# Attention block with latent keys, decay, expert routing and two layer norms

A Trainium2 kernel in raw Bass, and a series of changes to it. Each change is traced through the code, then its result is given.

The kernel walks NCH half sequences ("chunks"), each as TPC tiles of four heads by 128 keys. For every tile the tensor engine writes scores into bank[0] to bank[3], the vector engine corrects the tiles that cross the diagonal, the scalar engine takes the exponential, and outputs accumulates in bank[4]. Beside each tile the engines carry numbered side products for neighbouring chunks (projections and their norms of chunk c + 2, output projection, routing and experts of chunk c - 1), counted by side_ready when written and by side_kept when read. Pool, and at the start the vector engine too, splits the projections into parts that sync stores to stack_dram and loads back per quad of heads. Every order between engines is an explicit semaphore wait, and so are most orders between dependent instructions of one engine; a flag computed from the data decides whether a slower general path runs at the end.

## The inputs

The reference program's inputs, by name, type and shape:

~~~text
L0_attn_x: float32 [4, 1024, 128]
L0_attn_Wq: float32 [128, 128]
L0_attn_Wk: float32 [128, 128]
L0_attn_Wv: float32 [128, 128]
L0_attn_Wo: float32 [128, 128]
L0_attn_W_down_kv: float32 [128, 32]
L0_attn_W_up_k: float32 [32, 128]
L0_attn_W_up_v: float32 [32, 128]
L0_ffn_w_router: float32 [128, 8]
L0_ffn_fc1_w: float32 [8, 128, 256]
L0_ffn_fc2_w: float32 [8, 128, 128]
L0_ffn_gate_w: float32 [128, 256]
L0_ffn_up_w: float32 [128, 256]
L0_ffn_down_w: float32 [256, 128]
~~~

## The kernel

This version passes the check below. Parts that the changes do not touch are left out, as marked.

~~~python
from contextlib import ExitStack
import numpy as np
import concourse.bass as bass
from concourse import mybir
F32 = mybir.dt.float32
F32R = mybir.dt.float32r
BF16 = mybir.dt.bfloat16
I32 = mybir.dt.int32
U32 = mybir.dt.uint32
ALU = mybir.AluOpType
ACT = mybir.ActivationFunctionType
AX_X = mybir.AxisListType.X
P = 128
HEADS = 16
HD = 8
CLAMP = 10000.0
DECAY_RATE = 0.01 * 0.01
EPS = 1e-5
SCORE_LIMIT = 40.0
SUM_LIMIT = 1e16
NPART = 2
def shape_constants(S, D):
# ... lines 23 to 28 left out
    lane = np.tile(np.arange(8, dtype=np.float64), (P, 4))
# ... lines 30 to 33 left out
def block_kernel(nc, x, Wq, Wk, Wv, Wo, Wd, Wuk, Wuv, Wr, fc1, fc2, gate_w, up_w, down_w,
                 decay_rows, const_pack, decay_band, out):
    B, S, D = x.shape
    L = Wd.shape[1]
    E, _, F2 = fc1.shape
    F = F2 // 2
    NT = S // P
    HALF = S // 2
    CT = HALF // P
    NCH = B * 2
    QUADS = HEADS // 4
    NQ = NCH * QUADS
    TPC = QUADS * NT
    TILES = NCH * TPC
    NE = E + gate_w.shape[1] // F
    HROWS = NPART * NPART * HD
    SCALE = float(np.float32(1.0) / (np.sqrt(np.float32(D)) + np.float32(1e-8)))
    NORM_LIMIT = (SCORE_LIMIT / SCALE) ** 2
# ... lines 52 to 54 left out
    stack_dram = nc.dram_tensor("stack_dram", (2, NCH, HEADS * HROWS, 2 * HALF), F32, kind="Internal").ap()
    raw_dram = nc.dram_tensor("raw_dram", (2, P, S), F32, kind="Internal").ap()
    with ExitStack() as ctx:
        def sb(name, shape, dt=F32):
            return ctx.enter_context(nc.sbuf_tensor(name, shape, dt))
        def sem(name):
            return ctx.enter_context(nc.semaphore(name))
# ... lines 62 to 64 left out
        V = sb("V", [P, 2, NT, HEADS, HD + 1])
# ... lines 66 to 120 left out
        ps = ctx.enter_context(nc.psum_tensor("ps", [P, 8, HALF], F32))
        bank = [ps[:, n, :] for n in range(8)]
        OUT_BANK = 4
# ... lines 124 to 137 left out
        scores_ready, diag_done, exp_done, pv_done, o_evacuated = (sem(n) for n in (
            "scores_ready", "diag_done", "exp_done", "pv_done", "o_evacuated"))
        side_ready, side_kept = sem("side_ready"), sem("side_kept")
        tanh_done = sem("tanh_done")
        var_ready, rstd_ready, xn_ready = sem("var_ready"), sem("rstd_ready"), sem("xn_ready")
        gap_ready, gexp_ready = sem("gap_ready"), sem("gexp_ready")
        part_ready, acc_ready = sem("part_ready"), sem("acc_ready")
        var2_ready, rstd2_ready, out_ready = sem("var2_ready"), sem("rstd2_ready"), sem("out_ready")
        stored = [sem("stored0"), sem("stored1")]
        test_ready = sem("test_ready")
        fast_over = sem("fast_over")
        g_x_in, g_band_in, g_raw_out, g_loaded, g_res_in, g_stored = (sem(n) for n in (
            "g_x_in", "g_band_in", "g_raw_out", "g_loaded", "g_res_in", "g_stored"))
        g_pe, g_dve, g_act, g_chain = sem("g_pe"), sem("g_dve"), sem("g_act"), sem("g_chain")
        gp_pe, gp_dve, g_pairs = sem("gp_pe"), sem("gp_dve"), sem("g_pairs_begun")
        gf_pe, gf_dve, gf_act, gf_pool = sem("gf_pe"), sem("gf_dve"), sem("gf_act"), sem("gf_pool")
        block = ctx.enter_context(nc.Block())
        KT_ORDER = (0, 4, 1, 5, 2, 6, 3, 7)
        def crossing(c, kt):
            return kt // CT == c % 2
        crossings = [0]
        for n in range(2 * TILES):
            c, kt = n // 2 // TPC, KT_ORDER[n // 2 % NT]
            crossings.append(crossings[-1] + crossing(c, kt))
        def side_names(c):
            d, p = c - 1, c + 2
            has_d, has_p = 0 <= d < NCH, p < NCH
            names = []
            if has_d:
# ... lines 167 to 203 left out
        def side_bank(name):
            return bank[SIDE0 + numbers[name] % SIDES]
        at = [0]
        def small_tile(n, *dims):
            at[0] += n
            v = small[:, at[0] - n:at[0]]
            return v.rearrange("p (c k) -> p c k", c=CT) if dims else v
# ... lines 211 to 217 left out
        def stack_rows(n, p, i):
            return stack_dram[n, p].rearrange("(h i d) s -> i h d s", h=HEADS, i=NPART * NPART)[i]
        def stage_part(n, p, i):
            a = i // NPART if n == 0 else i % NPART
            return stage[:, p % 2, n, a, :, :].rearrange("r v s -> r (v s)").bitcast(F32)
        def tok(t):
            return slice(t * P, (t + 1) * P)
        def by_tile(v):
            return v.rearrange("p (t d) -> p t d", t=CT)
        PARTS = NPART * NPART * 16
        @block.sync
        def _(sp):
            def load_x(p):
                sp.dma_start(by_tile(x_tok[:, p % 2, :]), x_half[p]).then_inc(x_loaded[p % 2], 16)
            def load_res(d):
                if d >= 2:
                    sp.wait_ge(side_kept, numbers["wo", d - 2])
                sp.dma_start(by_tile(x_res[:, d % 2, :]), x_half[d]).then_inc(res_loaded[d % 2], 16)
            def load_quad(Q):
                c, g, u = Q // QUADS, Q % QUADS, Q % 2
                rows = slice(g * P, (g + 1) * P)
                sp.dma_start(keys[:, u, :, :, :].rearrange("r h v s -> r h (v s)").bitcast(F32),
                             stack_dram[1, c // 2 * 2:c // 2 * 2 + 2, rows, :].rearrange("h r s -> r h s")).then_inc(stack_loaded[u], 16)
                sp.dma_start(queries[:, u, :, :].rearrange("r v s -> r (v s)").bitcast(F32),
                             stack_dram[0, c, rows, :]).then_inc(stack_loaded[u], 16)
            def store_parts(n, p, s):
                for i in range(NPART * NPART):
                    sp.dma_start(stack_rows(n, p, i), stage_part(n, p, i)).then_inc(s, 16)
            def wait_stored(p):
                if p >= 2:
                    sp.wait_ge(parts_stored[p % 2], (p // 2) * 2 * PARTS)
            def store_out(d):
                sp.wait_ge(out_ready, d + 1)
                sp.dma_start(out_half[d], by_tile(outb[:, d % 2, :])).then_inc(stored[d % 2], 16)
            sp.dma_start(cpk[:, :], const_pack).then_inc(s_pack, 16)
            load_x(0)
            load_x(1)
            sp.dma_start(Wq_sb[:, :], Wq).then_inc(s_wq, 16)
            for v in range(2):
                sp.dma_start(rows_sb[:, v, :], decay_rows[v:v + 1, :].to_broadcast([P, S])).then_inc(s_rows, 16)
            sp.wait_ge(split_by_pool, 1)
            store_parts(1, 0, first_stored)
            sp.wait_ge(split_by_dve, 1)
# ... lines 261 to 270 left out
            sp.dma_start(Wr_sb[:, :], Wr).then_inc(s_wo, 16)
            sp.wait_ge(split_by_pool, 2)
            store_parts(0, 1, parts_stored[1])
            sp.dma_start(up_sb[:, 0:E, :], fc1.rearrange("e h n -> h e n")).then_inc(s_experts, 16)
# ... lines 275 to 278 left out
            for Q in range(NQ):
                c, g = Q // QUADS, Q % QUADS
                if Q + 2 < NQ:
                    sp.wait_ge(scores_ready, 2 * NT * (Q + 1))
                    n = (Q + 2) // QUADS
                    if (Q + 2) % QUADS == 0:
                        if n == 1:
                            sp.wait_ge(parts_stored[1], PARTS)
                        elif n % 2 == 0:
                            sp.wait_ge(parts_stored[0], n // 2 * 2 * PARTS)
                            sp.wait_ge(parts_stored[1], n // 2 * 2 * PARTS + PARTS)
                    load_quad(Q + 2)
                if g == 0:
                    load_res(c)
                    if c >= 2:
                        store_out(c - 2)
                if g == 1 and c + 2 < NCH:
                    for n in range(2):
                        sp.wait_ge(split_by_pool, 2 * c + 3 + n)
                        store_parts(n, c + 2, parts_stored[c % 2])
                if g == 2 and c + 4 < NCH:
                    load_x(c + 4)
            store_out(NCH - 2)
            store_out(NCH - 1)
            for q in range(2):
                sp.wait_ge(stored[q], 16 * NCH // 2)
            sp.sem_inc(fast_over, 1)
            sp.wait_ge(side_kept, numbers["flag", 0])
            fits = sp.value_load(flag[0:1, 0:1], min_val=0, max_val=P)
            with sp.If(fits < P):
                sp.dma_start(g_band, decay_band).then_inc(g_band_in, 16)
                for b in range(B):
                    if b:
                        sp.wait_ge(gp_dve, 5 * b)
                    for h in range(2):
                        sp.dma_start(by_tile(g_x[:, h * HALF:(h + 1) * HALF]), x_half[2 * b + h]).then_inc(g_x_in, 16)
                    sp.wait_ge(gp_dve, 5 * b + 5)
                    for n in range(2):
                        sp.dma_start(raw_dram[n], g_raw[:, n, :]).then_inc(g_raw_out, 16)
# ... lines 318 to 332 left out
        def _(pool):
            links = [0]
            def link(ins):
                links[0] += 1
                ins.then_inc(pool_chain, 1)
                pool.wait_ge(pool_chain, links[0])
            def split(n, p, v):
                h = p % 2
                src, tab = qk[:, h, n, :], rows_sb[:, v ^ n, h * HALF:(h + 1) * HALF]
                hi, lo = (stage[:, h, n, a, v, :] for a in range(NPART))
                nc.gpsimd.tensor_tensor(hi, src, tab, ALU.mult).then_inc(pool_chain, 1)
                links[0] += 1
                link(nc.gpsimd.tensor_tensor(pool_f[:, v, :], src, tab, ALU.mult))
                rest(nc.gpsimd.tensor_tensor(lo, pool_f[:, v, :], hi.bitcast(F32), ALU.subtract))
            def split_end():
                pool.wait_ge(pool_chain, links[0])
                pool.sem_inc(split_by_pool, 1)
            def square(n, p):
                src = qk[:, p % 2, n, :]
                return nc.gpsimd.tensor_tensor(squares[:, n, :], src, src, ALU.mult)
            def rest(ins):
                links[0] += 1
                ins.then_inc(pool_chain, 1)
            def ln1_power(d):
                pool.wait_ge(var_ready, d + 1)
                nc.gpsimd.tensor_tensor(rstd, var, mhalf, ALU.pow).then_inc(rstd_ready, 1)
            def ln2_power(d):
                pool.wait_ge(var2_ready, d + 1)
                nc.gpsimd.tensor_tensor(rstd2, var2, mhalf, ALU.pow).then_inc(rstd2_ready, 1)
            def gap_power(d):
                pool.wait_ge(gap_ready, d + 1)
                nc.gpsimd.tensor_tensor(gexp, ebase, gap, ALU.pow).then_inc(gexp_ready, 1)
            def add_part(d, e):
                q = d % 2
                pool.wait_ge(part_ready, d * E + e + 1)
                if e:
                    pool.wait_ge(acc_ready, d * E + e)
                elif d >= 2:
                    pool.wait_ge(side_kept, numbers["dn", d - 2, E])
                nc.gpsimd.tensor_tensor(acc[:, q, :], xn[:, q, :] if e == 0 else acc[:, q, :], part_e[:, e % 2, :], ALU.add).then_inc(acc_ready, 1)
            def squares_of(p):
                if p:
                    before = p - 1
                    pool.wait_ge(side_kept, numbers["norm", before])
                rest(square(0, p))
                square(1, p).then_inc(squared, 1)
            nc.gpsimd.memset(mhalf, -0.5).then_inc(consts_done, 1)
            nc.gpsimd.memset(ebase, float(np.e)).then_inc(consts_done, 1)
            pool.wait_ge(s_rows, 32)
            pool.wait_ge(first_kept, 3)
            split(1, 0, 0)
            split(1, 0, 1)
            split_end()
            pool.wait_ge(first_kept, 6)
            split(0, 1, 0)
            split(0, 1, 1)
# ... lines 389 to 391 left out
            def chunk(c):
# ... lines 393 to 395 left out
                if p < NCH:
                    pool.wait_ge(side_kept, numbers["q", p])
                    if p < 4:
                        pool.wait_ge(first_stored, 3 * PARTS)
                    if p == 3:
                        pool.wait_ge(parts_stored[1], PARTS)
                    elif p >= 4:
                        pool.wait_ge(parts_stored[p % 2], (p // 2 - 1) * 2 * PARTS + (PARTS if p % 2 else 0))
                    split(0, p, 0)
                if 0 <= d < NCH:
                    ln1_power(d)
                if p < NCH:
                    pool.wait_ge(side_kept, numbers["k", p])
                    squares_of(p)
                    split(0, p, 1)
# ... lines 411 to 419 left out
            for c in range(NCH + 2):
                chunk(c)
            pool.wait_ge(side_kept, numbers["flag", 0])
            fits = pool.value_load(flag[0:1, 0:1], min_val=0, max_val=P)
            with pool.If(fits < P):
# ... lines 425 to 433 left out
        def _(act):
# ... lines 435 to 439 left out
            act.wait_ge(fold_done, 1)
            nc.scalar.activation(wfold[:, 0, :], bank[2][:, 0:P], ACT.Copy).then_inc(fold_copied, 1)
            act.wait_ge(first_turned, 1)
            nc.scalar.activation(xT[:, 0, :], bank[0], ACT.Copy).then_inc(first_kept, 1)
            for k, dst, src in ((2, wfold[0:L, 1, :], bank[3][0:L, 0:P]), (3, wfold[:, 2, :], bank[5][:, 0:P]),
                                (4, wfold[:, 3, :], bank[6][:, 0:P])):
                act.wait_ge(fold_done, k)
                nc.scalar.activation(dst, src, ACT.Copy).then_inc(fold_copied, 1)
            act.wait_ge(first_turned, 2)
            nc.scalar.activation(xT[:, 1, :], bank[1], ACT.Copy).then_inc(first_kept, 1)
            def keep_first(k, h, n, src):
                act.wait_ge(first_ready, k)
                nc.scalar.activation(qk[:, h, n, :], src, ACT.Copy).then_inc(first_kept, 1)
            keep_first(1, 0, 1, bank[2])
            keep_first(2, 0, 0, bank[3])
            keep_first(3, 1, 1, bank[1])
            keep_first(4, 1, 0, bank[5])
            def tanh_part(d, e):
                act.wait_ge(side_ready, numbers["p", d, e])
                if e >= 2:
                    act.wait_ge(side_kept, numbers["p", d, e - 2])
                nc.scalar.activation(th[:, e % 2, :], side_bank(("p", d, e)), ACT.Tanh, scale=0.5).then_inc(tanh_done, 1)
            def exponential(n):
                m, j = n // 2, n % 2
                c, kt = m // TPC, KT_ORDER[m % NT]
                if m >= 2 and j == 0:
                    act.wait_ge(pv_done, m - 1)
                if crossing(c, kt):
                    act.wait_ge(diag_done, crossings[n + 1])
                else:
                    act.wait_ge(scores_ready, n + 1)
                nc.scalar.activation(probs[:, m % 2, 2 * j:2 * j + 2, :], ps[:, 2 * j:2 * j + 2, :], ACT.Exp, scale=SCALE).then_inc(exp_done, 1)
            def step(c, t):
                d, m = c - 1, c * TPC + t
                if d >= 0 and t >= 11 and t % 2 == 1 and t <= 11 + 2 * (NE - 1):
                    tanh_part(d, (t - 11) // 2)
                if m + 1 < TILES:
                    exponential(2 * m + 2)
                    exponential(2 * m + 3)
            exponential(0)
            exponential(1)
            for c in range(NCH + 1):
                for t in range(TPC):
                    step(c, t)
            act.wait_ge(side_kept, numbers["flag", 0])
            fits = act.value_load(flag[0:1, 0:1], min_val=0, max_val=P)
            with act.If(fits < P):
# ... lines 487 to 497 left out
        def _(pe):
            mm = nc.tensor.matmul
            def turn(dst, src):
                for t in range(CT):
                    last = nc.tensor.transpose(dst[:, tok(t)], src[:, tok(t)], ident)
                return last
# ... lines 504 to 508 left out
            pe.wait_ge(fold_copied, 1)
            mm(bank[3][0:L, 0:P], Wd_sb[:, :], wfold[:, 0, :], start=True, stop=True).then_inc(fold_done, 1)
            pe.wait_ge(x_loaded[1], 16)
            turn(bank[1], x_tok[:, 1, :]).then_inc(first_turned, 1)
            pe.wait_ge(fold_copied, 2)
            for n in range(2):
                mm(bank[5 + n][:, 0:P], wfold[0:L, 1, :], Wu_sb[:, n, :], start=True, stop=True).then_inc(fold_done, 1)
            pe.wait_ge(fold_copied, 4)
            pe.wait_ge(first_kept, 1)
            mm(bank[2], wfold[:, 2, :], xT[:, 0, :], start=True, stop=True).then_inc(first_ready, 1)
            pe.wait_ge(s_wq, 16)
            mm(bank[3], Wq_sb[:, :], xT[:, 0, :], start=True, stop=True).then_inc(first_ready, 1)
            pe.wait_ge(first_kept, 2)
            mm(bank[1], wfold[:, 2, :], xT[:, 1, :], start=True, stop=True).then_inc(first_ready, 1)
            mm(bank[5], Wq_sb[:, :], xT[:, 1, :], start=True, stop=True).then_inc(first_ready, 1)
            for h in range(2):
                dst = bank[6 + h]
                for t in range(CT):
                    last = mm(dst[:, tok(t)], xT[:, h, tok(t)], wfold[:, 3, :], start=True, stop=True)
                last.then_inc(first_ready, 1)
            def scores(n):
                m, j = n // 2, n % 2
                Q, c, kt = m // NT, m // TPC, KT_ORDER[m % NT]
                u = Q % 2
                if m % NT == 0 and j == 0:
                    pe.wait_ge(stack_loaded[u], 32 * (Q // 2 + 1))
                if n >= 2:
                    pe.wait_ge(exp_done, n - 1)
                cut = min(max(kt * P - c % 2 * HALF, 0), HALF)
                for v, lo, hi in ((1, 0, cut), (0, cut, HALF)):
                    if lo == hi:
                        continue
                    for i in (2 * j, 2 * j + 1):
                        rows = slice(i * HROWS, (i + 1) * HROWS)
                        last = mm(bank[i][:, lo:hi], keys[rows, u, kt // CT, v, tok(kt % CT)], queries[rows, u, v, lo:hi],
                                  start=True, stop=True)
                last.then_inc(scores_ready, 1)
            def outputs(m):
                Q, c, k = m // NT, m // TPC, m % NT
                g, kt = Q % QUADS, KT_ORDER[k]
                if m == 0:
                    pe.wait_ge(first_v_kept, 3)
                    pe.wait_ge(first_kept, 6)
                if k == 0 and Q:
                    pe.wait_ge(o_evacuated, Q)
                pe.wait_ge(exp_done, 2 * m + 2)
                for i in range(4):
                    last = mm(bank[OUT_BANK][32 * i:32 * i + HD + 1, :], V[:, c // 2 % 2, kt, 4 * g + i, :],
                              probs[:, m % 2, i, :], start=(k == 0), stop=(k == NT - 1))
                last.then_inc(pv_done, 1)
            count = [0]
            def side(name):
                count[0] += 1
                assert numbers[name] == count[0], name
                if count[0] > SIDES:
                    pe.wait_ge(side_kept, count[0] - SIDES)
                return side_bank(name)
            def turn_x(p):
                dst = side(("xT", p))
                pe.wait_ge(x_loaded[p % 2], 16 * (p // 2 + 1))
                turn(dst, x_tok[:, p % 2, :]).then_inc(side_ready, 1)
            def project(p, n):
                dst = side(("qk"[n], p))
                pe.wait_ge(side_kept, numbers["xT", p])
                mm(dst, wfold[:, 2, :] if n else Wq_sb[:, :], xT[:, p % 2, :], start=True, stop=True).then_inc(side_ready, 1)
            def values(p):
                dst = side(("v", p))
                for t in range(CT):
                    last = mm(dst[:, tok(t)], xT[:, p % 2, tok(t)], wfold[:, 3, :], start=True, stop=True)
                last.then_inc(side_ready, 1)
            def norms(p):
                dst = side(("norm", p))
                pe.wait_ge(squared, p + 1)
                for n in range(2):
                    last = mm(dst[32 * n:32 * n + 32, :], head_sum_h[:, :], squares[:, n, :], start=True, stop=True)
                last.then_inc(side_ready, 1)
            def turn_output(Q):
                dst = side(("o", Q))
                pe.wait_ge(o_evacuated, Q + 1)
                turn(dst, osb[:, Q % 2, :]).then_inc(side_ready, 1)
            def turn_a(d):
                dst = side(("a", d))
                pe.wait_ge(side_kept, numbers["o", 4 * d + 3])
                turn(dst, a_tok[:, d % 2, :]).then_inc(side_ready, 1)
            def out_project(d):
                dst = side(("wo", d))
                pe.wait_ge(s_wo, 32)
                pe.wait_ge(side_kept, numbers["a", d])
                for t in range(CT):
                    last = mm(dst[:, tok(t)], aT[:, tok(t)], Wo_sb[:, :], start=True, stop=True)
                last.then_inc(side_ready, 1)
            def turn_xn(d):
                dst = side(("x", d))
                pe.wait_ge(xn_ready, d + 1)
                turn(dst, xn[:, d % 2, :]).then_inc(side_ready, 1)
            def route(d):
                dst = side(("lg", d))
                pe.wait_ge(side_kept, numbers["x", d])
                for t in range(CT):
                    last = mm(dst[:, t * E:(t + 1) * E], xnT[:, tok(t)], Wr_sb[:, :], start=True, stop=True)
                last.then_inc(side_ready, 1)
            def up(d, e, k):
                dst = side(("pg"[k], d, e))
                if e == 0:
                    pe.wait_ge(s_experts, 5 * 16)
                mm(dst, up_sb[:, e, k * F:(k + 1) * F], xnT[:, :], start=True, stop=True).then_inc(side_ready, 1)
            def down(d, e):
                dst = side(("dn", d, e))
                pe.wait_ge(side_kept, numbers["g", d, min(e, E) if e < E else NE - 1])
                for t in range(CT):
                    last = mm(dst[:, tok(t)], hid[:, e % 3, tok(t)], dn_sb[:, e, :], start=True, stop=(e < E))
                    if e == E:
                        last = mm(dst[:, tok(t)], hid[:, (e + 1) % 3, tok(t)], dn_sb[:, e + 1, :], start=False, stop=True)
                last.then_inc(side_ready, 1)
            def test_sum():
                dst = side(("flag", 0))
                pe.wait_ge(test_ready, 1)
                mm(dst[0:1, 0:1], test[:, 2:3], ones, start=True, stop=True).then_inc(side_ready, 1)
            def beside(c, t):
                d, p = c - 1, c + 2
# ... lines 629 to 633 left out
                if t == 3 and has_d:
                    turn_a(d)
                if t == 4 and has_p:
                    project(p, 0)
                if t == 4 and c == NCH - 2:
                    test_sum()
                if t == 5 and has_d:
                    out_project(d)
                if t == 6 and has_p:
                    project(p, 1)
                    values(p)
                if t == 8 and has_d:
                    turn_xn(d)
                if t == 9 and c < NCH:
                    turn_output(4 * c)
                if t in (10, 13) and c == 0:
                    norms((t - 10) // 3)
                if t == 10 and has_d:
                    route(d)
                if t == (12 if c else 16) and has_p:
                    norms(p)
                e = (t - 10) // 2
                if 0 <= e < NE and has_d:
                    up(d, e, t % 2)
                    if t % 2 == 1 and 1 <= e <= E:
                        down(d, e - 1)
                if t in (17, 25) and c < NCH:
                    turn_output(4 * c + t // 8 - 1)
                if t == TPC - 1 and has_d:
                    down(d, E)
            pe.wait_ge(first_kept, 5)
            scores(0)
            scores(1)
            for c in range(NCH + 1):
                for t in range(TPC):
                    m = c * TPC + t
                    if m + 1 < TILES:
                        scores(2 * m + 2)
                        scores(2 * m + 3)
                    if m < TILES:
                        outputs(m)
                    beside(c, t)
            assert count[0] == len(numbers)
            pe.wait_ge(side_kept, numbers["flag", 0])
            fits = pe.value_load(flag[0:1, 0:1], min_val=0, max_val=P)
            with pe.If(fits < P):
                pe.wait_ge(fast_over, 1)
                for b in range(B):
                    pe.wait_ge(g_x_in, 32 * b + 32)
                    for h in range(2):
                        last = turn(bank[h], g_x[:, h * HALF:(h + 1) * HALF])
                    last.then_inc(gp_pe, 1)
                    pe.wait_ge(gp_dve, 5 * b + 2)
                    for n in range(2):
                        for h in range(2):
                            last = mm(bank[2 + 2 * n + h], wfold[:, 2, :] if n else Wq_sb[:, :], g_xT[:, h * HALF:(h + 1) * HALF],
                                      start=True, stop=True)
                    for h in range(2):
                        for t in range(CT):
                            last = mm(bank[6 + h][:, tok(t)], g_xT[:, tok(h * CT + t)], wfold[:, 3, :], start=True, stop=True)
                    last.then_inc(gp_pe, 1)
                    pe.wait_ge(gp_dve, 5 * b + 5)
                    with pe.Fori(0, HEADS // 2) as p:
                        for h in range(2):
# ... lines 698 to 739 left out
        def _(dve):
# ... lines 741 to 743 left out
            def link(ins):
                links[0] += 1
                ins.then_inc(dve_chain, 1)
                dve.wait_ge(dve_chain, links[0])
            def split(n, h):
                for v in range(2):
                    src, tab = qk[:, h, n, :], rows_sb[:, v ^ n, h * HALF:(h + 1) * HALF]
                    hi, lo = (stage[:, h, n, a, v, :] for a in range(NPART))
                    tt(hi, src, tab, ALU.mult).then_inc(dve_chain, 1)
                    links[0] += 1
                    link(tt(dve_f[:, :], src, tab, ALU.mult))
                    link(tt(lo, dve_f[:, :], hi.bitcast(F32), ALU.subtract))
                dve.sem_inc(split_by_dve, 1)
            def keep_values(p, src):
                copy(V[:, p // 2 % 2, CT * (p % 2):CT * (p % 2 + 1), :, 0:HD],
                     src.rearrange("r (t h d) -> r t h d", t=CT, h=HEADS)).then_inc(dve_chain, 1)
                links[0] += 1
                return nc.vector.bn_stats(vstat[:, p, :], src)
            dve.wait_ge(s_wkv, 80)
            tt(Wkv_sb[:, 2, :], Wkv_sb[:, 0, :], Wkv_sb[:, 1, :], ALU.add).then_inc(wkv_added, 1)
            nc.vector.memset(V[:, :, :, :, HD:HD + 1], 1.0).then_inc(first_v_kept, 1)
            link(nc.vector.memset(bank[OUT_BANK], 0.0))
            link(nc.vector.memset(test[:, 0:4], 1.0))
            dve.wait_ge(s_pack, 16)
            link(copy(head_sum_h[:, :], head_sum))
            dve.wait_ge(s_rows, 32)
            dve.wait_ge(first_kept, 4)
            split(0, 0)
            dve.wait_ge(first_kept, 5)
            split(1, 1)
            for h in range(2):
                dve.wait_ge(first_ready, 5 + h)
                keep_values(h, bank[6 + h]).then_inc(first_v_kept, 1)
            count = [0]
            def taken(name):
                count[0] += 1
                assert numbers[name] == count[0], name
                dve.wait_ge(side_ready, count[0])
                return side_bank(name)
            def keep(name, dst):
                copy(dst, taken(name)).then_inc(side_kept, 1)
            def normalise(Q):
                o = taken(("o", Q)).rearrange("t (c g r) -> t c g r", c=CT, g=4)
                d, g = Q // QUADS, Q % QUADS
                rv = rec[:, Q % 2, :].rearrange("t (c g) -> t c g", c=CT)
                link(nc.vector.reciprocal(rv, o[:, :, :, HD]))
                dst = a_tok[:, d % 2, :].rearrange("t (c h d) -> t c h d", c=CT, h=HEADS)[:, :, 4 * g:4 * g + 4, :]
                tt(dst, o[:, :, :, 0:HD], rv.unsqueeze(3).to_broadcast([P, CT, 4, HD]), ALU.mult).then_inc(side_kept, 1)
            def statistics(src, st, m, v, s):
                for t in range(CT):
                    last = nc.vector.bn_stats(st[:, t, :], src[:, tok(t)])
                link(last)
                for t in range(CT):
                    last = nc.vector.bn_aggr(m[:, t, :], st[:, t, :])
                link(last)
                ts(v, m[:, :, 1], EPS, None, ALU.add).then_inc(s, 1)
            def normal_rows(dst, src, m, r):
                for t in range(CT):
                    last = ts(dst[:, tok(t)], src[:, tok(t)], m[:, t, 0:1], r[:, t:t + 1], ALU.subtract, ALU.mult)
                return last
            def ln1_statistics(d):
                b = taken(("wo", d))
                dve.wait_ge(res_loaded[d % 2], 16 * (d // 2 + 1))
                tt(y_pre[:, :], b, x_res[:, d % 2, :], ALU.add).then_inc(side_kept, 1)
                dve.wait_ge(side_kept, numbers["wo", d])
                statistics(y_pre[:, :], stats, mv, var, var_ready)
            def ln1_rows(d):
                dve.wait_ge(rstd_ready, d + 1)
                normal_rows(xn[:, d % 2, :], y_pre[:, :], mv, rstd).then_inc(xn_ready, 1)
            def route_first(lg):
                for t in range(CT):
                    last = nc.vector.max(top8[:, t, :], logits[:, t, :])
                link(last)
                return tt(gap, top8[:, :, 1], top8[:, :, 0], ALU.subtract)
            def route_lanes():
                for t in range(CT):
                    last = nc.vector.max_index(top_i[:, t, :], top8[:, t, :], logits[:, t, :])
                link(last)
                link(copy(idx_f, top_i))
                lanes = lane8.rearrange("t (c e) -> t c e", c=CT)
                tt(eq1, lanes, idx_f[:, :, 0:1].to_broadcast([P, CT, E]), ALU.is_equal)
                link(tt(eq2, lanes, idx_f[:, :, 1:2].to_broadcast([P, CT, E]), ALU.is_equal))
            def route_weights():
                link(ts(w2, gexp, 2.0, 2.0, ALU.mult, ALU.add))
                link(nc.vector.reciprocal(w1, w2))
                link(tt(w2, gexp, w1, ALU.mult))
                tt(eq1, eq1, w1.unsqueeze(2).to_broadcast([P, CT, E]), ALU.mult)
                link(tt(eq2, eq2, w2.unsqueeze(2).to_broadcast([P, CT, E]), ALU.mult))
                link(tt(weights, eq1, eq2, ALU.add))
            def keep_norms(p):
                b = taken(("norm", p))
                nc.vector.reduce_max(nmax[:, 0, p:p + 1], b[0:64, :], AX_X).then_inc(dve_chain, 1)
                links[0] += 1
                nc.vector.reduce_sum(nmax[:, 1, p:p + 1], b[0:64, :], AX_X).then_inc(side_kept, 1)
            def twice_silu(d, e):
                b = taken(("p", d, e))
                dve.wait_ge(tanh_done, d * NE + e + 1)
                stt(silu[:, e % 2, :], th[:, e % 2, :], 1.0, b, ALU.add, ALU.mult).then_inc(side_kept, 1)
            def hidden(d, e):
                b = taken(("g", d, e))
                dve.wait_ge(side_kept, numbers["p", d, e])
                tt(hid[:, e % 3, :], silu[:, e % 2, :], b, ALU.mult).then_inc(side_kept, 1)
            def weigh(d, e):
                b = taken(("dn", d, e))
                if d * E + e >= 2:
                    dve.wait_ge(acc_ready, d * E + e - 1)
                tt(by_tile(part_e[:, e % 2, :]), by_tile(b), weights[:, :, e:e + 1].to_broadcast([P, CT, P]), ALU.mult).then_inc(side_kept, 1)
                dve.wait_ge(side_kept, numbers["dn", d, e])
                dve.sem_inc(part_ready, 1)
            def finish(d):
                b = taken(("dn", d, E))
                dve.wait_ge(acc_ready, d * E + E)
                if d >= 2:
                    dve.wait_ge(stored[d % 2], 16 * (d // 2))
                stt(outb[:, d % 2, :], b, 0.5, acc[:, d % 2, :], ALU.mult, ALU.add).then_inc(side_kept, 1)
            def ln2_statistics(d):
                dve.wait_ge(side_kept, numbers["dn", d, E])
                statistics(outb[:, d % 2, :], stats2, mv2, var2, var2_ready)
            def ln2_rows(d):
                dve.wait_ge(rstd2_ready, d + 1)
                normal_rows(outb[:, d % 2, :], outb[:, d % 2, :], mv2, rstd2).then_inc(out_ready, 1)
# ... lines 865 to 877 left out
            def fix_diagonal(n):
                m, j = n // 2, n % 2
                c, kt = m // TPC, KT_ORDER[m % NT]
                if not crossing(c, kt):
                    return
                dve.wait_ge(scores_ready, n + 1)
                d = ps[:, 2 * j:2 * j + 2, tok(kt % CT)]
                tt(d, d, diag_fix.unsqueeze(1).to_broadcast([P, 2, P]), ALU.mult).then_inc(diag_done, 1)
            def evacuate(Q):
                dve.wait_ge(pv_done, NT * (Q + 1))
                copy(osb[:, Q % 2, :], bank[OUT_BANK]).then_inc(o_evacuated, 1)
            def take(c, t):
# ... lines 890 to 894 left out
                    ln2_statistics(c - 2)
                if t == 2 and has_d:
                    normalise(4 * d + 3)
                if t == 3 and has_p:
                    keep(("xT", p), xT[:, p % 2, :])
                if t == 3 and c >= 2:
                    ln2_rows(c - 2)
                if t == 3 and c == NCH - 2:
                    bounds_test()
                if t == 4 and has_d:
                    keep(("a", d), aT[:, :])
                if t == 5 and has_p:
                    if p < 4:
                        dve.wait_ge(squared, p - 1)
                    else:
                        dve.wait_ge(split_by_pool, 2 * (p - 2))
                    keep(("q", p), qk[:, p % 2, 0, :])
                if t == 5 and c == NCH - 2:
                    copy(flag[0:1, 0:1], taken(("flag", 0))[0:1, 0:1]).then_inc(side_kept, 1)
                if t == 6 and has_d:
                    ln1_statistics(d)
                if t == 7 and has_p:
                    keep(("k", p), qk[:, p % 2, 1, :])
                if t == 7 and has_d:
                    ln1_rows(d)
                if t == 7 and has_p:
                    keep_values(p, taken(("v", p))).then_inc(side_kept, 1)
                if t == 9 and has_d:
                    keep(("x", d), xnT[:, :])
                if t == 10 and c < NCH:
                    normalise(4 * c)
                if t in (11, 14) and c == 0:
                    keep_norms((t - 11) // 3)
                if t == 11 and has_d:
                    b = taken(("lg", d))
                    copy(logits, b[:, 0:CT * E].rearrange("t (c e) -> t c e", c=CT)).then_inc(side_kept, 1)
                    dve.wait_ge(side_kept, numbers["lg", d])
                    route_first(b).then_inc(gap_ready, 1)
                if t == 12 and has_d:
                    route_lanes()
                if t == (13 if c else 17) and has_p:
                    keep_norms(p)
                if t == 13 and has_d:
                    dve.wait_ge(gexp_ready, d + 1)
                    route_weights()
                e = (t - 11) // 2
                if 0 <= e < NE and has_d:
                    if t % 2 == 1:
                        twice_silu(d, e)
                    else:
                        hidden(d, e)
                        if 1 <= e <= E:
                            weigh(d, e - 1)
# ... lines 948 to 960 left out
            assert count[0] == len(numbers)
            dve.wait_ge(side_kept, numbers["flag", 0])
            fits = dve.value_load(flag[0:1, 0:1], min_val=0, max_val=P)
            with dve.If(fits < P):
                dve.wait_ge(fast_over, 1)
                dve.wait_ge(g_band_in, 16)
                dve.sem_inc(g_chain, 1)
                for b in range(B):
                    dve.wait_ge(gp_pe, 2 * b + 1)
                    for h in range(2):
                        copy(g_xT[:, h * HALF:(h + 1) * HALF], bank[h]).then_inc(gp_dve, 1)
                    dve.wait_ge(gp_pe, 2 * b + 2)
                    for n in range(2):
                        copy(g_raw[:, n, :], ps[:, 2 + 2 * n:4 + 2 * n, :].rearrange("p a s -> p (a s)")).then_inc(gp_dve, 1)
                    copy(g_V, ps[:, 6:8, :].rearrange("p a s -> p (a s)")).then_inc(gp_dve, 1)
                    with dve.Fori(0, HEADS // 2) as p:
                        dve.wait_ge(g_loaded, p * 32 + (b * HEADS // 2 * 32 + 32))
                        dve.sem_inc(g_pairs, 1)
                        for h in range(2):
                            with dve.Fori(0, NT) as t:
                                n = p * 16 + h * 8 + t
                                base = b * HEADS * NT
                                k = [0]
                                def g_link(ins):
                                    k[0] += 1
                                    ins.then_inc(g_chain, 1)
                                    dve.wait_ge(g_chain, n * 9 + (base * 9 + 1 + k[0]))
                                g_link(copy(g_q, g_qk[:, 0, h, bass.ds(t * P, P)]))
                                dve.wait_ge(g_pe, n * 3 + (base * 3 + 1))
                                g_link(ts(g_scores, ps[:, 0:2, :].rearrange("p a s -> p (a s)"), SCALE, -CLAMP, ALU.mult, ALU.max))
# ... lines 991 to 1000 left out
                    for h in range(2):
# ... lines 1002 to 1019 left out
                        for e in range(NE):
# ... lines 1021 to 1030 left out
                            if e == NE - 1 and d:
                                dve.wait_ge(g_stored, 16 * d)
                            tt(dst, xn[:, 0, :] if e == 0 else acc[:, 0, :], part_e[:, 0, :], ALU.add).then_inc(gf_dve, 1)
                            dve.wait_ge(gf_dve, 28 * d + 8 + 2 * e)
                        statistics(outb[:, 0, :], stats2, mv2, var2, gf_dve)
                        dve.wait_ge(gf_pool, 3 * d + 3)
                        normal_rows(outb[:, 0, :], outb[:, 0, :], mv2, rstd2).then_inc(gf_dve, 1)
_INS = ["L0_attn_x", "L0_attn_Wq", "L0_attn_Wk", "L0_attn_Wv", "L0_attn_Wo", "L0_attn_W_down_kv", "L0_attn_W_up_k",
        "L0_attn_W_up_v", "L0_ffn_w_router", "L0_ffn_fc1_w", "L0_ffn_fc2_w", "L0_ffn_gate_w", "L0_ffn_up_w", "L0_ffn_down_w"]
def kernel(**inputs):
# ... lines 1041 to 1046 left out
    for name, a in [(n, inputs[n]) for n in _INS] + list(consts.items()):
        a = np.ascontiguousarray(a)
        arrays[f"in_{name}"] = a
        args.append(nc.dram_tensor(f"in_{name}", a.shape, mybir.dt.from_np(a.dtype), kind="ExternalInput").ap())
    out = nc.dram_tensor("out_0", shape, F32, kind="ExternalOutput").ap()
# ... lines 1052 to 1055 left out
~~~

## The check

Each version is built for the chip and then run in the instruction-level simulator with its race detector on. The run must end, and the outputs must be finite and agree with the reference within bounds. A version can fail by a data race (a PSUM bank conflict among them), a semaphore race, a deadlock, NaN or inf, wrong values, a read of memory that it has not written, or a refusal by the build. The simulator fills memory that was never written with NaN and refuses most reads of bytes that still belong to an earlier tile.

## Change 1, to the kernel above

This one passes the check and is taken as given; some later changes start from it.

~~~diff
--- before.py
+++ after.py
@@ -149,7 +149,7 @@
         g_x_in, g_band_in, g_raw_out, g_loaded, g_res_in, g_stored = (sem(n) for n in (
             "g_x_in", "g_band_in", "g_raw_out", "g_loaded", "g_res_in", "g_stored"))
         g_pe, g_dve, g_act, g_chain = sem("g_pe"), sem("g_dve"), sem("g_act"), sem("g_chain")
-        gp_pe, gp_dve, g_pairs = sem("gp_pe"), sem("gp_dve"), sem("g_pairs_begun")
+        gp_pe, gp_dve = sem("gp_pe"), sem("gp_dve")
         gf_pe, gf_dve, gf_act, gf_pool = sem("gf_pe"), sem("gf_dve"), sem("gf_act"), sem("gf_pool")
         block = ctx.enter_context(nc.Block())
         KT_ORDER = (0, 4, 1, 5, 2, 6, 3, 7)
@@ -923,8 +923,9 @@
                     keep(("x", d), xnT[:, :])
                 if t == 10 and c < NCH:
                     normalise(4 * c)
-                if t in (11, 14) and c == 0:
-                    keep_norms((t - 11) // 3)
+                if t == 11 and c == 0:
+                    keep_norms(0)
+                    keep_norms(1)
                 if t == 11 and has_d:
                     b = taken(("lg", d))
                     copy(logits, b[:, 0:CT * E].rearrange("t (c e) -> t c e", c=CT)).then_inc(side_kept, 1)
@@ -975,7 +976,7 @@
                     copy(g_V, ps[:, 6:8, :].rearrange("p a s -> p (a s)")).then_inc(gp_dve, 1)
                     with dve.Fori(0, HEADS // 2) as p:
                         dve.wait_ge(g_loaded, p * 32 + (b * HEADS // 2 * 32 + 32))
-                        dve.sem_inc(g_pairs, 1)
+                        dve.sem_inc(dve_chain, 1)
                         for h in range(2):
                             with dve.Fori(0, NT) as t:
                                 n = p * 16 + h * 8 + t
~~~

## Change 2, to the kernel above

~~~diff
--- before.py
+++ after.py
@@ -548,7 +548,6 @@
                 g, kt = Q % QUADS, KT_ORDER[k]
                 if m == 0:
                     pe.wait_ge(first_v_kept, 3)
-                    pe.wait_ge(first_kept, 6)
                 if k == 0 and Q:
                     pe.wait_ge(o_evacuated, Q)
                 pe.wait_ge(exp_done, 2 * m + 2)
~~~

The change removes the tensor engine's wait for first_kept to reach 6 ahead of the first call of outputs. Two things are to be checked: whether keep_first(4, 1, 0, bank[5]) has read bank[5] before the first side product is written there, and whether the exp_done wait in outputs(0) orders the tensor engine after every first_kept copy.

first_kept rises once for each of the two xT copies and once for each of the four keep_first calls, so its sixth step is the scalar copy out of bank[5]. Side products are written only from `beside(c, t)`, which the loop calls after `outputs(m)`. Ahead of outputs(0) the tensor engine issues scores(0) to scores(3), into bank[0] to bank[3], and `pe.wait_ge(first_kept, 5)` stands before them, covering the copy out of bank[1]. outputs(0) itself writes bank[4]. The first side product therefore lies behind every wait of outputs(0).

Among those waits `pe.wait_ge(exp_done, 2 * m + 2)` remains, with value 2 for m = 0. Each exponential raises exp_done by 1, so 2 needs exponential(1). In the scalar engine's program both calls follow `keep_first(4, 1, 0, bank[5])`, and the Trainium skill's page "PSUM — Partial Sum Buffer" calls ScalarE's queue a strict FIFO. When exp_done is 2, bank[5] has been read. V stays guarded by first_v_kept at 3: one memset and two keep_values.

Verdict: it passes the check.

Result: the version passed the check.

## Change 3, on top of change 1

~~~diff
--- before.py
+++ after.py
@@ -292,12 +292,15 @@
                     load_res(c)
                     if c >= 2:
                         store_out(c - 2)
-                if g == 1 and c + 2 < NCH:
-                    for n in range(2):
-                        sp.wait_ge(split_by_pool, 2 * c + 3 + n)
-                        store_parts(n, c + 2, parts_stored[c % 2])
-                if g == 2 and c + 4 < NCH:
+                if g == 1 and c + 4 < NCH:
+                    sp.wait_ge(side_kept, numbers["xT", c + 2])
                     load_x(c + 4)
+                if g == 2 and c + 2 < NCH:
+                    sp.wait_ge(split_by_pool, 2 * c + 3)
+                    store_parts(0, c + 2, parts_stored[c % 2])
+                if g == 3 and c + 2 < NCH:
+                    sp.wait_ge(split_by_pool, 2 * c + 4)
+                    store_parts(1, c + 2, parts_stored[c % 2])
             store_out(NCH - 2)
             store_out(NCH - 1)
             for q in range(2):
@@ -452,8 +455,8 @@
                 nc.scalar.activation(qk[:, h, n, :], src, ACT.Copy).then_inc(first_kept, 1)
             keep_first(1, 0, 1, bank[2])
             keep_first(2, 0, 0, bank[3])
-            keep_first(3, 1, 1, bank[1])
-            keep_first(4, 1, 0, bank[5])
+            keep_first(3, 1, 1, bank[5])
+            keep_first(4, 1, 0, bank[6])
             def tanh_part(d, e):
                 act.wait_ge(side_ready, numbers["p", d, e])
                 if e >= 2:
@@ -519,10 +522,10 @@
             pe.wait_ge(s_wq, 16)
             mm(bank[3], Wq_sb[:, :], xT[:, 0, :], start=True, stop=True).then_inc(first_ready, 1)
             pe.wait_ge(first_kept, 2)
-            mm(bank[1], wfold[:, 2, :], xT[:, 1, :], start=True, stop=True).then_inc(first_ready, 1)
-            mm(bank[5], Wq_sb[:, :], xT[:, 1, :], start=True, stop=True).then_inc(first_ready, 1)
+            mm(bank[5], wfold[:, 2, :], xT[:, 1, :], start=True, stop=True).then_inc(first_ready, 1)
+            mm(bank[6], Wq_sb[:, :], xT[:, 1, :], start=True, stop=True).then_inc(first_ready, 1)
             for h in range(2):
-                dst = bank[6 + h]
+                dst = (bank[7], bank[0])[h]
                 for t in range(CT):
                     last = mm(dst[:, tok(t)], xT[:, h, tok(t)], wfold[:, 3, :], start=True, stop=True)
                 last.then_inc(first_ready, 1)
@@ -548,7 +551,6 @@
                 g, kt = Q % QUADS, KT_ORDER[k]
                 if m == 0:
                     pe.wait_ge(first_v_kept, 3)
-                    pe.wait_ge(first_kept, 6)
                 if k == 0 and Q:
                     pe.wait_ge(o_evacuated, Q)
                 pe.wait_ge(exp_done, 2 * m + 2)
@@ -646,11 +648,12 @@
                     turn_xn(d)
                 if t == 9 and c < NCH:
                     turn_output(4 * c)
-                if t in (10, 13) and c == 0:
-                    norms((t - 10) // 3)
+                if t == 10 and c == 0:
+                    norms(0)
+                    norms(1)
                 if t == 10 and has_d:
                     route(d)
-                if t == (12 if c else 16) and has_p:
+                if t == 12 and has_p:
                     norms(p)
                 e = (t - 10) // 2
                 if 0 <= e < NE and has_d:
@@ -661,7 +664,7 @@
                     turn_output(4 * c + t // 8 - 1)
                 if t == TPC - 1 and has_d:
                     down(d, E)
-            pe.wait_ge(first_kept, 5)
+            pe.wait_ge(first_kept, 6)
             scores(0)
             scores(1)
             for c in range(NCH + 1):
@@ -773,7 +776,7 @@
             split(1, 1)
             for h in range(2):
                 dve.wait_ge(first_ready, 5 + h)
-                keep_values(h, bank[6 + h]).then_inc(first_v_kept, 1)
+                keep_values(h, (bank[7], bank[0])[h]).then_inc(first_v_kept, 1)
             count = [0]
             def taken(name):
                 count[0] += 1
@@ -904,10 +907,6 @@
                 if t == 4 and has_d:
                     keep(("a", d), aT[:, :])
                 if t == 5 and has_p:
-                    if p < 4:
-                        dve.wait_ge(squared, p - 1)
-                    else:
-                        dve.wait_ge(split_by_pool, 2 * (p - 2))
                     keep(("q", p), qk[:, p % 2, 0, :])
                 if t == 5 and c == NCH - 2:
                     copy(flag[0:1, 0:1], taken(("flag", 0))[0:1, 0:1]).then_inc(side_kept, 1)
@@ -933,7 +932,7 @@
                     route_first(b).then_inc(gap_ready, 1)
                 if t == 12 and has_d:
                     route_lanes()
-                if t == (13 if c else 17) and has_p:
+                if t == 13 and has_p:
                     keep_norms(p)
                 if t == 13 and has_d:
                     dve.wait_ge(gexp_ready, d + 1)
~~~

The change moves the first projections and values to other PSUM banks, spreads sync's part stores and x load over other quads, regroups the norms, and drops or moves several waits. Two things are to be checked: whether sync issues every store counted by the parts_stored waits before load_quad ahead of those waits, and whether keep_values(1) has read bank[0] before scores(0) writes it.

At c = 1, g = 2 the next quad opens chunk n = 2, and sync waits for parts_stored[1] to reach 2 * PARTS + PARTS = 192. Chunk 3 supplies 128 of these, yet its two stores now stand behind that wait: one later in the same pass, one at g == 3. Sync would stop there. This pass first waits for scores_ready 112, so it lies far beyond scores(0).

The values of half 1 now go to bank[0], and keep_values(1) copies them and then runs bn_stats on them after first_ready 6. Only that bn_stats raises first_v_kept for the half. The tensor engine goes to scores(0) after first_kept 6, which counts scalar copies, and stack_loaded[0], whose stores depend on splits that the vector engine issues before keep_values. It awaits first_v_kept only in outputs(0). scores(0) writes bank[0] with i = 0, so this write and the bn_stats read share a bank with no order.

The deleted squared wait before keep(("q", 2)) is another fault, but that call needs project(2, 0) at t == 4, after scores(0).

Verdict: it fails with a data race.

Result: the version failed with a data race.

~~~text
PsumBankConflict: PSUM bank conflict (core 0): PE WRITE(ps) and the earlier DVE READ(ps) both use PSUM bank 0, partitions 0-31, and nothing orders them: the earlier instruction is DVE instruction #21 and engine PE is only synchronized with DVE instructions through #17. Two engines may not access one 2048-byte PSUM bank within the same 32-partition quadrant at the same time, reads included and whether or not their bytes overlap (here partitions 0-127 on DVE and 0-127 on PE): the bank is one single-ported RAM per partition and the hardware does not arbitrate. On trn2 the NEFF runs to completion and NRT reports TRAINIUM_NC_ERROR_TYPE_PSUM_COLLISION (NRT_EXEC_COMPLETED_WITH_ERR, code 1004), a colliding read can return corrupted data and a colliding Activation or DVE write is mostly dropped; measured for every pairing of a PE write, an Activation read or write and a DVE read or write in one block, clean across quadrants and across banks. Order the two with a semaphore wait, or put them on different banks. (neuron-cc's scheduler fences such pairs, in a pass concourse does not run; Tile serializes the accesses to each PSUM bank.)
[cut]
~~~

## Change 4, on top of change 1

~~~diff
--- before.py
+++ after.py
@@ -292,12 +292,15 @@
                     load_res(c)
                     if c >= 2:
                         store_out(c - 2)
-                if g == 1 and c + 2 < NCH:
-                    for n in range(2):
-                        sp.wait_ge(split_by_pool, 2 * c + 3 + n)
-                        store_parts(n, c + 2, parts_stored[c % 2])
-                if g == 2 and c + 4 < NCH:
+                if g == 1 and c + 4 < NCH:
+                    sp.wait_ge(side_kept, numbers["xT", c + 2])
                     load_x(c + 4)
+                if g == 2 and c + 2 < NCH:
+                    sp.wait_ge(split_by_pool, 2 * c + 3)
+                    store_parts(0, c + 2, parts_stored[c % 2])
+                if g == 3 and c + 2 < NCH:
+                    sp.wait_ge(split_by_pool, 2 * c + 4)
+                    store_parts(1, c + 2, parts_stored[c % 2])
             store_out(NCH - 2)
             store_out(NCH - 1)
             for q in range(2):
@@ -646,11 +649,12 @@
                     turn_xn(d)
                 if t == 9 and c < NCH:
                     turn_output(4 * c)
-                if t in (10, 13) and c == 0:
-                    norms((t - 10) // 3)
+                if t == 10 and c == 0:
+                    norms(0)
+                    norms(1)
                 if t == 10 and has_d:
                     route(d)
-                if t == (12 if c else 16) and has_p:
+                if t == 12 and has_p:
                     norms(p)
                 e = (t - 10) // 2
                 if 0 <= e < NE and has_d:
@@ -904,10 +908,6 @@
                 if t == 4 and has_d:
                     keep(("a", d), aT[:, :])
                 if t == 5 and has_p:
-                    if p < 4:
-                        dve.wait_ge(squared, p - 1)
-                    else:
-                        dve.wait_ge(split_by_pool, 2 * (p - 2))
                     keep(("q", p), qk[:, p % 2, 0, :])
                 if t == 5 and c == NCH - 2:
                     copy(flag[0:1, 0:1], taken(("flag", 0))[0:1, 0:1]).then_inc(side_kept, 1)
@@ -933,7 +933,7 @@
                     route_first(b).then_inc(gap_ready, 1)
                 if t == 12 and has_d:
                     route_lanes()
-                if t == (13 if c else 17) and has_p:
+                if t == 13 and has_p:
                     keep_norms(p)
                 if t == 13 and has_d:
                     dve.wait_ge(gexp_ready, d + 1)
~~~

The change spreads sync's part stores and x load over other quads, issues norms(0) and norms(1) together, moves a later norm, and drops the waits ahead of keep(("q", p)). Two things are to be checked: whether the vector engine can keep norm 0 while the tensor engine waits on squared in norms(1), and whether sync issues every store counted by load_quad's preceding parts_stored waits ahead of them.

norms(0) raises side_ready with its last matmul before norms(1) waits for squared 2. keep_norms(0) waits for that side_ready and raises side_kept, on which squares_of(1) waits; the call itself needs nothing from norms(1), but fix_diagonal(24) stands ahead of it and waits for scores_ready 25, which the tensor engine raises only behind norms(1), so these engines would stop there. This meeting belongs to t == 10 and 11.

At c = 1, g = 2 sync waits for parts_stored[1] to reach 192 before load_quad(8). Chunk 3 supplies 128 of these, but its stores now come after that wait, at the end of g == 2 and at g == 3. Sync would stop there, a second fault, but only after scores_ready 112, in chunk 1.

Chunk 0 holds an earlier fault. At t == 5, with p = 2, `keep(("q", p), qk[:, p % 2, 0, :])` overwrites qk[:, 0, 0, :], which Pool's square(0, 0) reads in squares_of(0). The deleted `dve.wait_ge(squared, p - 1)` asked for squared 1. What remains is side_ready from project(2, 0), issued at t == 4, while the tensor engine first waits for squared in norms(0) at t == 10. The copy may overwrite the projection while Pool squares it.

Verdict: it fails with a data race.

Result: the version failed with a data race.

~~~text
RaceCondition: Single-core race (core 0)
WRITE(qk) without proper synchronization with prior op READ(qk) which is Pool instruction #20, but this WRITE is only synchronized with Pool instructions through #13.
Prior Instruction I-495 :  PL TensorTensor out=[dt.bfloat16@squares_set:[[1024, 128], [1, 512]]] in=[dt.float32@qk_set:[[2048, 128], [1, 512]], dt.float32@qk_set:[[2048, 128], [1, 512]]] op=AluOpType.mult  update:S[pool_chain]++1
Current Instruction I-9079 : DVE TensorCopy wait:S[side_ready]>=2 out=[dt.float32@qk_set:[[2048, 128], [1, 512]]] in=[dt.float32@ps_set+3584:[[4096, 128], [1, 512]]]  update:S[side_kept]++1
~~~
